# A change to a kernel

A Trainium2 kernel in raw Bass. Each change is traced through the code before it is run; then its result is given, and at the end why.

## The inputs

From the reference program:

~~~python
kernel_name = 'mk_recurrent_d1_jaxref_r8_e7a584'
_drawn_inputs = setup_inputs
def setup_inputs(seed: int=0):
    np.random.seed(seed)
    _w = jnp.asarray
    def _L0_attn_setup():
        import jax, jax.numpy as jnp
        import numpy as np
        DIM = 512
        N_HEADS = 32
        HEAD_DIM = DIM // N_HEADS
        key = jax.random.key(seed)
        k0, k1, k2, k3, k4 = jax.random.split(key, 5)
        B, T = (2, 256)
        x = jax.random.normal(k0, (B, T, DIM), dtype=jnp.float32)
        s = 1.0 / np.sqrt(DIM)
        wq = jax.random.normal(k1, (DIM, DIM), dtype=jnp.float32) * s
        wk = jax.random.normal(k2, (DIM, HEAD_DIM), dtype=jnp.float32) * s
        wv = jax.random.normal(k3, (DIM, HEAD_DIM), dtype=jnp.float32) * s
        wo = jax.random.normal(k4, (DIM, DIM), dtype=jnp.float32) * s
        return {'x': x, 'wq': wq, 'wk': wk, 'wv': wv, 'wo': wo}
    _L0_attn_in = _L0_attn_setup()
    def _L0_ffn_setup():
        import jax, jax.numpy as jnp
        import numpy as np
        THRESHOLD = 3.0
        def _ste_quant_rows(a):
            scale = jnp.max(jnp.abs(a), axis=-1, keepdims=True) / 127.0
            scale = jnp.maximum(scale, 1e-08)
            q = jnp.clip(jnp.round(a / scale), -127.0, 127.0) * scale
            return a + jax.lax.stop_gradient(q - a)
        def _linear8bit(x, W, b):
            col_max = jnp.max(jnp.abs(x), axis=tuple(range(x.ndim - 1)))
            outlier = col_max > THRESHOLD
            x_in = jnp.where(outlier, 0.0, x)
            x_out = jnp.where(outlier, x, 0.0)
            y = _ste_quant_rows(x_in) @ _ste_quant_rows(W).T
            y = y + x_out @ W.T + b
            return y
        key = jax.random.key(seed)
        k1, k2, k3, k4, k5 = jax.random.split(key, 5)
        dim1, dim2 = (512, 2048)
        x = jax.random.normal(k1, (4, 256, dim1), dtype=jnp.float32)
        W1 = jax.random.normal(k2, (dim2, dim1), dtype=jnp.float32) * 0.02
        b1 = jax.random.normal(k3, (dim2,), dtype=jnp.float32) * 0.01
        W2 = jax.random.normal(k4, (dim1, dim2), dtype=jnp.float32) * 0.02
        b2 = jax.random.normal(k5, (dim1,), dtype=jnp.float32) * 0.01
        return {'x': x, 'W1': W1, 'b1': b1, 'W2': W2, 'b2': b2}
    _L0_ffn_in = _L0_ffn_setup()
    _d = {'L0_attn_x': _L0_attn_in['x'], 'L0_attn_wq': _L0_attn_in['wq'], 'L0_attn_wk': _L0_attn_in['wk'], 'L0_attn_wv': _L0_attn_in['wv'], 'L0_attn_wo': _L0_attn_in['wo'], 'L0_ffn_W1': _L0_ffn_in['W1'], 'L0_ffn_b1': _L0_ffn_in['b1'], 'L0_ffn_W2': _L0_ffn_in['W2'], 'L0_ffn_b2': _L0_ffn_in['b2']}
    _x0 = _d['L0_attn_x']
    _d['L0_attn_x'] = jax.random.normal(jax.random.fold_in(jax.random.key(seed), 1), (4, 512, 512), dtype=_x0.dtype)
    del _x0
    return _d
def setup_inputs(seed=0):
    import zlib
    import numpy as np
    out = dict(_drawn_inputs(seed))
    spreads = {}
    factors = {'L0_ffn_b1': 64.0, 'L0_ffn_b2': 62.185}
    for name, (base, spread) in spreads.items():
        noise = np.random.default_rng([zlib.crc32(name.encode()), seed]).standard_normal(out[name].shape)
        drawn = base * np.exp(spread * noise) if base else spread * noise
        out[name] = jnp.asarray(drawn.astype(out[name].dtype))
    for name, factor in factors.items():
        out[name] = (out[name] * factor).astype(out[name].dtype)
    return out
~~~

## The kernel

This version passes the check below. Parts that the changes do not touch are left out, as marked.

~~~python
from contextlib import ExitStack
import concourse.bass as bass
from concourse import mybir
ALU = mybir.AluOpType
ACT = mybir.ActivationFunctionType
AX_X = mybir.AxisListType.X
F32 = mybir.dt.float32
F32R = mybir.dt.float32r
BF16 = mybir.dt.bfloat16
P = 128
BANK = 512
LN_EPS = 1e-5
# ... lines 13 to 15 left out
MAGIC = 12582912.0
SPARE, RUN, STEP = 100, 5, 2.0 ** 25
def block_layernorm_attention_ffn(nc, x, wq, wk, wv, wo, W1, b1, W2, b2, out):
    B, T, D = x.shape
    HD = wk.shape[1]
    H = D // HD
    F = W1.shape[0]
    N = B * T
    KT = D // P
    NT = N // P
    QT = T // P
    FT = F // P
    HPF = P // HD
    U = B * KT
    NPAIR = HPF // 2
# ... lines 31 to 39 left out
    w1q_d = nc.dram_tensor("w1_rounded_scratch", (2, P, D), F32, kind="Internal").ap()
    w2p_d = nc.dram_tensor("w2_parts_scratch", (FT, 2, P, D), F32, kind="Internal").ap()
    with ExitStack() as whole:
        def sem(name):
            return whole.enter_context(nc.semaphore(name))
        def sb_in(ctx):
            return lambda name, shape, dt=F32: ctx.enter_context(nc.sbuf_tensor(name, shape, dt))
        sb = sb_in(whole)
        ps = whole.enter_context(nc.psum_tensor("ps", [P, 8, BANK], F32))
        ident = sb("ident", [P, P])
        magic_row = sb("magic_row", [P, D])
        inlier_row = sb("inlier_row", [P, D])
        b1_col = sb("b1_col", [P, FT])
        big_h = sb("big_h", [P, KT, N], F32R)
        big_l = sb("big_l", [P, KT, N], F32R)
# ... lines 55 to 57 left out
        ob = sb("projected_rows", [P, 2, D])
        w1t_0 = sb("w1t_first", [P, D])
# ... lines 60 to 63 left out
        sa = sb_in(attn_ctx)
        woh = sa("woh", [P, KT, D], F32R)
        wol = sa("wol", [P, KT, D], F32R)
        km = sa("km", [P, B, 2, T], F32R)
        ks = sa("ks", [P, B, 2, T], F32R)
        vones = sa("vones", [P, B, QT, 2 * HD])
        stack = [sa("stack0", [P, NPAIR, T], F32R)]
        later_q = sa("later_q", [P, P])
        def fill_spare(i):
            spare = slice(6 * HD, P)
# ... lines 74 to 94 stand in the diff
        sd = sp_("sd", [P, NT])
        rstd = sp_("rstd", [P, NT])
        nt_ = sp_("newton", [P, NT])
        shift = sp_("shift", [P, NT])
# ... lines 99 to 109 stand in the diff
        s_wload = {n: sem(f"{n}_loaded") for n in ("wo", "wkv", "b1")}
        s_wq = sem("wq_loaded")
        s_wkvz = sem("wkv_zeroed")
        s_pool = sem("pool_step")
        s_const = sem("constants_ready")
# ... lines 115 to 120 left out
        s_pa = sem("a_bank_full")
        s_pah = sem("a_bank_high_taken")
        s_paf = sem("a_bank_free")
        s_tl = sem("rows_low_ready")
        s_wh = sem("weights_high_ready")
        s_wl = sem("weights_low_ready")
        s_qkv = sem("qkv_issued")
        s_magc = sem("column_magic_ready")
        s_z = sem("spare_rows_filled")
        s_kz = sem("later_keys_marked")
        s_ks = sem("score_keys_ready")
        s_sq = [[sem(f"stack{i}_queries{hp}") for hp in range(NPAIR)] for i in range(3)]
        def stack_queries(sp, u):
            b, f = divmod(u, KT)
            tok = slice(T * b, T * (b + 1))
            for hp in range(NPAIR):
                src = slice(2 * HD * hp, 2 * HD * (hp + 1))
                for n, part in enumerate((big_h, big_l, big_h)):
# ... lines 139 to 155 stand in the diff
            return rows[:, :, :].rearrange("p k (o n) -> p k o n", o=1).broadcast_to([P, KT, 6, HD])
        def tiles_of(part):
            if part < 2:
                return slice(QT // 2 * part, QT // 2 * (part + 1))
# ... lines 160 to 165 stand in the diff
                def load_rows(g):
                    if g == 0:
# ... lines 168 to 180 left out
                for g in range(B):
# ... lines 182 to 184 left out
                    if g + 2 <= B:
                        sp.wait_ge(s_xns, 16 * (g + 1))
                        sp.wait_ge(s_pa, a_at[("t", g, KT - 1)] + 1)
                        if g + 2 < B:
                            load_rows(g + 2)
                        else:
                            sp.dma_start(wo_in, wo.rearrange("(k p) n -> p k n", p=P)).then_inc(s_wload["wo"], 16)
                    if g == 1:
                        sp.wait_ge(s_paf, a_at[("q", 0, 0)] + 1)
                        stack_queries(sp, 0)
# ... lines 195 to 205 stand in the diff
                nc.gpsimd.affine_select(out=ident[:, :], in_=ident[:, :], compare_op=ALU.is_equal, fill=0.0,
                                        base=0, pattern=[[-1, P]], channel_multiplier=1).then_inc(s_const, 1)
                scale = float(HD) ** -0.5
# ... lines 209 to 216 stand in the diff
                    step(nc.gpsimd.affine_select(out=band[:, :], in_=band[:, :], compare_op=ALU.is_ge,
                                                 fill=0.0, base=-lo, pattern=[[0, 1]], channel_multiplier=1))
                    step(nc.gpsimd.affine_select(out=band[:, :], in_=band[:, :], compare_op=ALU.is_ge,
# ... lines 220 to 222 left out
                nc.gpsimd.memset(vones[:, :, :, :], 1.0).then_inc(s_const, 1)
                nc.gpsimd.memset(ones_b[:, :], 1.0)
                pool.wait_ge(s_const, 1)
                nc.gpsimd.tensor_copy(ident_b[:, :], ident[:, :]).then_inc(s_const, 1)
                def steps_along(tile, values):
# ... lines 228 to 232 left out
                    step(nc.gpsimd.affine_select(out=tile[:, :], in_=tile[:, :], compare_op=ALU.is_ge, fill=0.0,
                                                 base=-SPARE, pattern=[[0, P]], channel_multiplier=1))
                steps_along(later_q, [STEP ** -s for s in range(RUN)] + [0.0])
# ... lines 236 to 254 stand in the diff
                def deviation(part):
                    act.wait_ge(s_ve, part + 1)
                    r = tiles_of(part)
                    nc.scalar.activation(sd[:, r], ve[:, r], ACT.Sqrt).then_inc(s_sd, 1)
                def normalize(g):
                    act.wait_ge(s_sh, g + 1)
                    for i in range(QT * g, QT * (g + 1) if g else QT // 2):
                        rows = xa[:, i % (2 * QT), :]
                        nc.scalar.activation(rows, rows, ACT.Identity, bias=shift[:, i:i + 1],
                                             scale=rstd[:, i:i + 1]).then_inc(s_xn, 1)
# ... lines 265 to 277 left out
                for kind, g, k in a_order:
                    if kind == "t":
# ... lines 280 to 282 left out
                        if g == 0 and k == KT - 1:
                            for w in range(KT // 2, KT):
                                nc.scalar.copy(wqh[:, w, :], wq_in[w]).then_inc(s_wh, 1)
                        if k == KT - 1 and g + 1 < B:
                            deviation(g + 2)
                    if kind == "kv":
                        n = a_at[("kv", g, 0)]
# ... lines 290 to 305 stand in the diff
                def step(ins):
                    steps[0] += 1
                    ins.then_inc(s_dve, 1)
                    dve.wait_ge(s_dve, steps[0])
                def layernorm(part):
# ... lines 311 to 328 left out
                    if part != 1:
                        nc.vector.scalar_tensor_tensor(out=shift[:, r], in0=mv[:, r, 0], scalar=-1.0, in1=rstd[:, r],
                                                       op0=ALU.mult, op1=ALU.mult).then_inc(s_sh, 1)
                    else:
                        dve.wait_ge(s_xn, QT // 2)
                        for i in range(QT // 2, QT):
                            nc.vector.tensor_scalar(xa[:, i, :], xa[:, i, :], mv[:, i, 0:1], rstd[:, i:i + 1],
                                                    ALU.subtract, ALU.mult).then_inc(s_xn, 1)
# ... lines 337 to 346 stand in the diff
                weight_low(wkvl[:, :, 7 * HD:P], wv_in[:, :, :], wkvh[:, :, 7 * HD:P], 2)
                for k in range(KT // 2):
                    weight_low(wql[:, k, :], wq_in[k], wqh[:, k, :], 3 + k)
                for kind, g, k in a_order:
                    n = a_at[(kind, g, k)]
                    if kind == "t":
                        dve.wait_ge(s_pah, high_at[("t", g, k)] + 1)
                        if g >= 2:
                            dve.wait_ge(s_qkv, g - 1)
                        nc.vector.tensor_tensor(xtl[g % 2][:, k, :], ps[:, n % 8, :],
                                                xth[g % 2][:, k, :].bitcast(F32), ALU.subtract).then_inc(s_tl, 1)
                        if g == 0 and k == KT - 1:
                            for w in range(KT // 2, KT):
                                weight_low(wql[:, w, :], wq_in[w], wqh[:, w, :], 3 + w)
# ... lines 361 to 386 stand in the diff
                                              ps[:, n % 8, :].rearrange("p (j c) -> p j c", c=P)[:, :, P - HD:P]
                                              ).then_inc(s_paf, 1)
                    if kind == "b1":
                        dve.wait_ge(s_pa, n + 1)
                        nc.vector.tensor_copy(b1_col[:, :], ps[:, n % 8, 0:FT]).then_inc(s_paf, 1)
                        dve.wait_ge(s_const, ALL_READY)
                        step(nc.vector.tensor_reduce(colm[:, :], colmax[:, :, :], AX_X, ALU.max))
                        step(nc.vector.tensor_scalar(magc[:, :], colm[:, :], THRESHOLD, MAGIC, ALU.is_le,
                                                     ALU.mult))
                        for c in range(KT):
# ... lines 397 to 408 stand in the diff
                def bank(use):
                    n = a_at[use]
                    if n >= 8:
# ... lines 412 to 425 stand in the diff
                    dst = bank((kind, g, k))
                    if kind == "t":
                        if g == 0:
                            if k:
                                continue
                            for j in range(QT):
                                pe.wait_ge(s_xn, j + 1)
                                for f in range(KT):
                                    last = nc.tensor.transpose(ps[:, f, P * j:P * (j + 1)], xa[:, j, P * f:P * (f + 1)],
                                                               ident[:, :])
                                    if j == QT - 1:
                                        last.then_inc(s_pa, 1)
# ... lines 438 to 443 left out
                        last.then_inc(s_pa, 1)
                    if kind == "kv":
                        if g == 0:
                            pe.wait_ge(s_wkvz, 2)
                            pe.wait_ge(s_wl, 2)
                        three(dst, lambda k: wkvh[:, k, :], lambda k: wkvl[:, k, :],
                              lambda k: xh[:, k, :], lambda k: xl[:, k, :],
                              ready=KT * g + 1).then_inc(s_pa, 1)
                    if kind == "q":
                        c = slice(P * k, P * (k + 1))
                        three(dst, lambda k: wqh[:, k, c], lambda k: wql[:, k, c],
# ... lines 455 to 461 stand in the diff
                            if j == QT - 2:
                                last.then_inc(s_qkv, 1)
                        last.then_inc(s_pa, 1)
# ... lines 465 to 480 stand in the diff
        ta = sa("ta", [P, T // 32, 32])
        tb = sa("tb", [P, T // 32, 32])
        rec = sa("rec", [P, 2, T // 32])
# ... lines 484 to 489 left out
        tail_rows = sa("tail_rows", [P, 2, D])
        w1_rec = sa("w1_rec", [P, 2])
        xs = sa("xs", [P, 3])
        MAXB, STB, PVB, MISCB = (0, 1, 2), (3, 4, 5), 6, 7
# ... lines 494 to 496 left out
        PIECES = [[(0, True, 0, 2)], [(1, False, 0, 2), (1, True, 0, 2)], [(2, False, 0, 2)],
                  [(2, True, 0, 2), (3, True, 0, 2)], [(3, False, 0, 1)], [(3, False, 1, 1)]]
        BANKS = [(0, 0, 1), (0, 1, 1), (0, 2, 1), (0, 3, 1), (1, 0, 1), (1, 1, 1), (1, 2, 1), (1, 3, 1),
                 (2, 0, 2), (2, 2, 2), (3, 0, 4)]
        NB = len(BANKS)
# ... lines 502 to 547 left out
        MAX_AT = 3
        STEPS = CH * (U + 3) + LAG
        PV_AT = {11: (0, 0), 16: (0, 1), 22: (1, 0), 27: (1, 1)}
# ... lines 551 to 556 stand in the diff
        EVENLY = (3, 7, 12, 16)
        PROJECT_AT = spread_over([(j, EVENLY) for j in range(QT)])
        PROJECT_NEXT_TO_LAST = spread_over([(0, EVENLY), (1, EVENLY), (2, (0, 2, 4, 6)), (2, (8, 10, 12, 14))])
# ... lines 560 to 569 left out
        def projected(g, after=0):
# ... lines 571 to 586 left out
        def tail_tile(g, after=0):
# ... lines 588 to 607 left out
        def ring_free(engine, use):
            if use:
                kind, i = use
# ... lines 611 to 623 left out
        with nc.Block() as block:
# ... lines 625 to 630 left out
            def quantize_x(dve, i, part):
                if part == 0:
# ... lines 633 to 635 left out
                    nc.vector.tensor_reduce(xs[:, 0:1], xm[:, :], AX_X, ALU.max,
                                            apply_absolute_value=True).then_inc(s_xst, 1)
# ... lines 638 to 644 left out
                if part == 3:
                    dve.wait_ge(s_xst, 3 * i + 3)
                    nc.vector.scalar_tensor_tensor(out=xm[:, :], in0=xi[:, :], scalar=xs[:, 0:1],
                                                   in1=magic_row[:, :], op0=ALU.mult,
                                                   op1=ALU.add).then_inc(s_xt, 1)
            @block.sync
            def _(sp):
# ... lines 652 to 657 stand in the diff
                        sp.wait_ge(s_z, u + 1)
                    sp.wait_ge(s_mh, u + 1)
                    sp.dma_start(stack[u % 3][6 * HD:6 * HD + 4, :, :].bitcast(F32),
# ... lines 661 to 705 left out
            @block.gpsimd
            def _(pool):
# ... lines 708 to 715 stand in the diff
                            pool.wait_ge(s_xes, 16 * u)
                        nc.gpsimd.tensor_tensor(xm[:, :], xi[:, :], inlier_row[:, :],
                                                ALU.mult).then_inc(s_xm, 1)
                    u = unit_at(g, XROUND_AT)
                    if u >= 0:
                        pool.wait_ge(s_xt, u + 1)
                        nc.gpsimd.tensor_tensor(xm[:, :], xm[:, :], magic_row[:, :],
                                                ALU.subtract).then_inc(s_xr, 1)
# ... lines 724 to 735 left out
                    if u >= 0:
                        pool.wait_ge(s_ah, u + 1)
                        nc.gpsimd.tensor_tensor(attended(big_l, u), tb[:, :, :].rearrange("p a b -> p (a b)"),
                                                attended(big_h, u).bitcast(F32), ALU.subtract).then_inc(s_al, 1)
                    u, s_ = scored(g)
                    p, i = divmod(s_, NB)
                    if u >= 0 and s_ < 2 * NB and i + 1 in KT_END:
                        kt = KT_END.index(i + 1)
                        pool.wait_ge(s_exp, 2 * NB * u + NB * p + KT_END[kt])
# ... lines 745 to 747 left out
                        nc.gpsimd.affine_select(out=d, in_=d, compare_op=ALU.is_ge, fill=0.0, base=0,
                                                pattern=[[0, NPAIR], [1, P]],
# ... lines 750 to 762 stand in the diff
                        o = P_OFF[kt] + h0 * w
                        nc.scalar.activation(probs[p][:, o:o + nh * w], ps[:, STB[n % NST], 0:nh * w],
# ... lines 765 to 792 left out
            def _(dve):
                steps = [0]
                def step(ins, wait=True):
                    steps[0] += 1
                    ins.then_inc(s_d2, 1)
                    if wait:
                        dve.wait_ge(s_d2, steps[0])
# ... lines 800 to 820 left out
                for g in range(STEPS):
                    if g < CH * U:
# ... lines 823 to 831 left out
                        else:
                            qt, _, p0, npar = PIECES[m][0]
# ... lines 834 to 854 left out
                    if unit_at(g, W1_SCALE_AT) == U - 1:
                        dve.wait_ge(s_w1n[0], 16)
                        nc.vector.tensor_reduce(w1_rec[:, 0:1], xi[:, :], AX_X, ALU.max,
                                                apply_absolute_value=True).then_inc(s_w1st, 1)
# ... lines 859 to 867 left out
                    if unit_at(g, W2_SCALE_AT) == U - 1:
                        dve.wait_ge(s_w2p, 16)
                        nc.vector.tensor_reduce(cst[:, 2:3], probs[0][:, 0:F], AX_X, ALU.max,
                                                apply_absolute_value=True).then_inc(s_w2st, 1)
# ... lines 872 to 876 left out
                    if unit_at(g, W1_LOW_AT) == U - 1:
                        dve.wait_ge(s_w1hi, 1)
                        dve.wait_ge(s_sm[(U - 1) % 3], 16 * ((U - 1) // 3 + 1))
                        nc.vector.tensor_tensor(flat[1], ps[:, STB[0], :], flat[0].bitcast(F32),
                                                ALU.subtract).then_inc(s_w1lo, 1)
                    if maximized(g, 0) >= 0:
# ... lines 883 to 887 left out
                        nc.vector.tensor_copy(high.bitcast(F32R), whole).then_inc(s_rh, 1)
                        dve.wait_ge(s_rh, u + 1)
# ... lines 890 to 898 stand in the diff
                        pe.wait_ge(s_sq[u % 3][hp], 16 * 3 * (u // 3 + 1))
                    bank, before = ring_at["p", n]
                    ring_free(pe, before)
                    bank, o = ps[:, bank, :], 0
                    for qt, own, p0, npar in PIECES[m]:
                        rows = slice(0, P if own else 6 * HD)
# ... lines 905 to 914 left out
                def scores(u, s):
                    p, i = divmod(s, NB)
                    kt, h0, nh = BANKS[i]
                    w = T - P * kt
# ... lines 919 to 924 stand in the diff
                                           ks[:, u // KT, p, P * kt:P * (kt + 1)],
# ... lines 926 to 931 stand in the diff
                        pe.wait_ge(s_msk, masked_count(u, p, kt))
                        w = T - P * kt
                        for j in range(NPAIR):
                            o = P_OFF[kt] + j * w
                            ins = nc.tensor.matmul(ps[32 * j:32 * j + 32, PVB, P * kt:T],
                                                   vones[:, u // KT, kt, :], probs[p][:, o:o + w],
                                                   start=(kt == 0), stop=(kt == QT - 1))
                    ins.then_inc(s_pv, 1)
                def misc_bank(use):
                    before = [o for o in misc[:misc_at[use]] if bank_of(o) == bank_of(use)]
                    if before:
                        kind, i, j = before[-1]
# ... lines 944 to 964 left out
                def maxima(u):
# ... lines 966 to 972 left out
                    for qt in range(QT):
                        last = nc.tensor.transpose(dst[0:2 * HPF, P * qt:P * (qt + 1)],
                                                   row_hl[:, u % 2, qt, :, :].rearrange("p n h -> p (n h)"),
                                                   ident[:, :])
                    last.then_inc(s_mt, 1)
# ... lines 978 to 983 stand in the diff
                    for at, (p, group) in PV_AT.items():
                        if unit_at(g, at) >= 0:
# ... lines 986 to 1052 left out
        HB, SQ = 4, 32
# ... lines 1054 to 1134 left out
        with nc.Block() as block:
# ... lines 1136 to 1143 left out
            def _(sp):
# ... lines 1145 to 1159 left out
                def load_w1_turned(f):
                    sp.wait_ge(s_w1k[f % 2], X_LOADED + 16 * (f // 2))
                    for b in range(HB):
                        rows = w1q_d[f % 2, :, :].rearrange("(a i) (b n) -> b i a n", a=HB, b=HB)[b]
# ... lines 1164 to 1758 left out
~~~

## The check

Each version is built for the chip and then run in the instruction-level simulator with its race detector on. The run must end, and the outputs must be finite and agree with the reference within bounds. A version can fail by a data race, a semaphore race, a deadlock, NaN or inf, wrong values, a read of memory that it has not written, or a refusal by the build. The simulator fills memory that was never written with NaN and refuses most reads of bytes that still belong to an earlier tile. The race detector takes semaphore waits and drains, with what follows from them, as order. Queue order serves between TensorE's matmuls and transposes, except in the row-tile case below; on another engine it does not order a compute instruction's write after an earlier compute instruction's read, whatever the distance. It also counts as data races, when nothing orders them, two engines on one PSUM bank and 32-partition quadrant, reads included; two matmuls from different row tiles of one tiling mode into one bank and quadrant; and two Pool instructions in which different Q7 cores both read or both write the same 16 partitions, the cores being counted from each operand's start partition. A wait on an engine's compute instruction covers its earlier compute instructions. Most reads of SBUF or PSUM bytes last written under another tensor's name are refused, padding included.

## Change 1, to the kernel above

~~~diff
--- before.py
+++ after.py
@@ -74,21 +74,27 @@
             return nc.gpsimd.tensor_copy(stack[i][spare, :, :].rearrange("r h (j k) -> r (h j) k", k=P),
                                          later_q[spare, :].rearrange("r (o k) -> r o k", o=1)
                                          .broadcast_to([P - 6 * HD, NPAIR * QT, P]))
+        cols = sa("cols", [P, 4])
+        later_k = sa("later_k", [P, P])
+        ones_b = sa("ones_b", [P, P], BF16)
+        until_scored = ExitStack()
+        su = sb_in(until_scored)
+        wqh = su("wqh", [P, KT, D], F32R)
+        wql = su("wql", [P, KT, D], F32R)
+        xth = [su(f"xth{i}", [P, KT, BANK], F32R) for i in range(2)]
+        xtl_1 = su("xtl1", [P, KT, BANK], F32R)
         prep = ExitStack()
         sp_ = sb_in(prep)
+        xtl = [sp_("xtl0", [P, KT, BANK], F32R), xtl_1]
         ident_b = sp_("ident_b", [P, P], BF16)
-        ones_b = sp_("ones_b", [P, P], BF16)
         xa = sp_("xa", [P, 2 * QT, D])
         wk_in = sp_("wk_in", [P, KT, HD])
         wv_in = sp_("wv_in", [P, KT, HD])
-        wqh = sp_("wqh", [P, KT, D], F32R)
-        wql = sp_("wql", [P, KT, D], F32R)
         wkvh, wkvl = w1h_0, w1l_0
-        xth = [sp_(f"xth{i}", [P, KT, BANK], F32R) for i in range(2)]
-        xtl = [sp_(f"xtl{i}", [P, KT, BANK], F32R) for i in range(2)]
         wq_in = [ob[:, 0, :], ob[:, 1, :], w1t_0[:, :], magic_row[:, :]]
         wo_in = xa[:, 0:KT, :]
-        kvf, kvh, kvl = ob[:, 0, :], ob[:, 1, :], w1t_0[:, :]
+        kvf, kvh = ob[:, 0, :], ob[:, 1, :]
+        diag = w1t_0[:, 0:KT * P // 2].bitcast(BF16).rearrange("p (c k) -> p c k", k=P)
         bnst = sp_("bnst", [P, NT, 6])
         mv = sp_("mv", [P, NT, 2])
         ve = sp_("ve", [P, NT])
@@ -99,11 +105,8 @@
         colmax = sp_("colmax", [P, KT, B])
         colm = sp_("colm", [P, KT])
         magc = sp_("magc", [P, KT])
-        diag = sp_("diag", [P, KT, P], BF16)
-        cols = sp_("cols", [P, 6])
         band = sp_("band", [P, 1])
         b1_in = sp_("b1_in", [FT, P])
-        later_k = sp_("later_k", [P, P])
         s_x0 = [sem(f"x_tile{j}_loaded_then_later_stage") for j in range(QT)]
         X_LOADED = 16
         s_x = [None] + [sem(f"x_loaded{g}") for g in range(1, B)]
@@ -139,17 +142,21 @@
                     sp.dma_start(stack[u % 3][2 * HD * n:2 * HD * (n + 1), hp, :].bitcast(F32),
                                  part[src, f, tok].bitcast(F32)).then_inc(s_sq[u % 3][hp], 16)
         a_order = [("t", 0, k) for k in range(KT)]
-        for g in range(B):
-            a_order += [("kv", g, 0), ("q", g, 0)]
-            if g + 1 < B:
-                a_order += [("q", g, k) for k in range(1, 3)]
-                a_order += [("t", g + 1, k) for k in range(KT)]
-                a_order += [("q", g, k) for k in range(3, KT)] + [("v", g, 0)]
+        for g in range(B - 1):
+            at = 3 if g + 2 < B else 2
+            a_order += [("kv", g, 0)] + [("q", g, k) for k in range(at)]
+            a_order += [("t", g + 1, k) for k in range(KT)]
+            if g + 2 < B:
+                a_order += [("q", g, 3), ("v", g, 0)]
             else:
-                a_order += [("q", g, k) for k in range(1, KT - 2)] + [("v", g, 0), ("b1", 0, 0)]
-                a_order += [("q", g, KT - 2), ("magic", 0, 0), ("q", g, KT - 1)]
-        a_at = {use: n for n, use in enumerate(a_order)}
-        high_at = {use: n for n, use in enumerate(u for u in a_order if u[0] in ("t", "kv", "q"))}
+                a_order += [("q", g, 2), ("v", g, 0), ("b1", 0, 0), ("q", g, 3)]
+        LAST = B - 1
+        late = [("magic", 0, 0), ("kv", LAST, 0), ("q", LAST, 0), ("q", LAST, 1), ("v", LAST, 0),
+                ("q", LAST, 2), ("q", LAST, 3)]
+        a_at = {use: n for n, use in enumerate(a_order + late)}
+        high_at = {use: n for n, use in enumerate([u for u in a_order if u[0] in ("t", "kv", "q")] + late)}
+        def late_low_count(k):
+            return len(a_order) + k + 1
         def keys_of(weights):
             return weights[:, :, 0:6 * HD].rearrange("p k (c n) -> p k c n", n=HD)
         def repeated(rows):
@@ -160,6 +167,30 @@
             return slice(QT * (part - 1), QT * part)
         def rows_of(g):
             return slice(QT * (g % 2), QT * (g % 2 + 1))
+        pool_steps = [0]
+        def score_keys(pool, g):
+            low = slice(4 * HD, 6 * HD)
+            pool.wait_ge(s_pah, high_at[("kv", g, 0)] + 1)
+            pool_steps[0] += 1
+            nc.gpsimd.tensor_tensor(kvh[low, :], kvf[low, :], kvh[low, :], ALU.subtract).then_inc(s_pool, 1)
+            pool.wait_ge(s_pool, pool_steps[0])
+            for p in range(2):
+                pool_steps[0] += 1
+                nc.gpsimd.tensor_tensor(km[:, g, p, :], kvh, cols[:, p:p + 1].broadcast_to([P, T]),
+                                        ALU.mult).then_inc(s_pool, 1)
+            pool.wait_ge(s_pool, pool_steps[0])
+            for p in range(2):
+                nc.gpsimd.tensor_tensor(ks[:, g, p, :], km[:, g, p, :].bitcast(F32),
+                                        cols[:, 2 + p:3 + p].broadcast_to([P, T]), ALU.add).then_inc(s_ks, 1)
+            pool.wait_ge(s_ks, 2 * (g + 1))
+            for p in range(2):
+                nc.gpsimd.tensor_copy(km[6 * HD:P, g, p, :].rearrange("r (j k) -> r j k", k=P),
+                                      later_k[6 * HD:P, :].rearrange("r (o k) -> r o k", o=1)
+                                      .broadcast_to([P - 6 * HD, QT, P])).then_inc(s_kz, 1)
+        def product(pe, dst, n, lh, ll, rh, rl):
+            k, part = divmod(n, 3)
+            left, right = ((lh, rh), (lh, rl), (ll, rh))[part]
+            return nc.tensor.matmul(dst, left(k), right(k), start=(n == 0), stop=(n == 3 * KT - 1))
         with nc.Block() as block:
             @block.sync
             def _(sp):
@@ -195,11 +226,10 @@
                 sp.wait_ge(s_xns, 16 * B)
             @block.gpsimd
             def _(pool):
-                steps = [0]
                 def step(ins):
-                    steps[0] += 1
+                    pool_steps[0] += 1
                     ins.then_inc(s_pool, 1)
-                    pool.wait_ge(s_pool, steps[0])
+                    pool.wait_ge(s_pool, pool_steps[0])
                 nc.gpsimd.memset(wkvh[:, :, 6 * HD:7 * HD].bitcast(F32), 0.0).then_inc(s_wkvz, 1)
                 nc.gpsimd.memset(wkvl[:, :, 6 * HD:7 * HD].bitcast(F32), 0.0).then_inc(s_wkvz, 1)
                 step(nc.gpsimd.memset(ident[:, :], 1.0))
@@ -209,8 +239,8 @@
                 bands = []
                 for p in range(2):
                     bands += [(p, HD * p, HD, scale), (p, 2 * HD + HD * p, HD, scale),
-                              (2 + p, 4 * HD + HD * p, HD, scale),
-                              (4 + p, 6 * HD + p, 1, -1.0), (4 + p, 6 * HD + 2 + p, 1, -1.0)]
+                              (p, 4 * HD + HD * p, HD, scale),
+                              (2 + p, 6 * HD + p, 1, -1.0), (2 + p, 6 * HD + 2 + p, 1, -1.0)]
                 step(nc.gpsimd.memset(cols[:, :], 0.0))
                 for n, lo, size, v in bands:
                     step(nc.gpsimd.memset(band[:, :], v))
@@ -236,19 +266,14 @@
                 steps_along(later_k, [-STEP ** t for t in range(RUN + 1)])
                 fill_spare(0).then_inc(s_z, 1)
                 pool.wait_ge(s_z, 1)
-                for g in range(B):
-                    pool.wait_ge(s_paf, a_at[("kv", g, 0)] + 1)
-                    if g:
-                        pool.wait_ge(s_kz, 2 * g)
-                    for p in range(2):
-                        nc.gpsimd.tensor_tensor(ks[:, g, p, :], km[:, g, p, :].bitcast(F32),
-                                                cols[:, 4 + p:5 + p].broadcast_to([P, T]), ALU.add).then_inc(s_ks, 1)
-                    pool.wait_ge(s_ks, 2 * (g + 1))
-                    for p in range(2):
-                        nc.gpsimd.tensor_copy(km[6 * HD:P, g, p, :].rearrange("r (j k) -> r j k", k=P),
-                                              later_k[6 * HD:P, :].rearrange("r (o k) -> r o k", o=1)
-                                              .broadcast_to([P - 6 * HD, QT, P])).then_inc(s_kz, 1)
-                pool.wait_ge(s_kz, 2 * B)
+                for g in range(B - 1):
+                    score_keys(pool, g)
+                for k in range(KT):
+                    pool.wait_ge(s_wh, 2 + KT + k + 1)
+                    nc.gpsimd.tensor_tensor(wol[:, k, :], wo_in[:, k, :], woh[:, k, :].bitcast(F32),
+                                            ALU.subtract).then_inc(s_wl, 1)
+                pool.wait_ge(s_wl, 2 + KT + KT)
+                pool.wait_ge(s_kz, 2 * (B - 1))
             IDENT_READY, COLS_READY, ALL_READY = 1, 2, 3
             @block.scalar
             def _(act):
@@ -290,16 +315,18 @@
                         act.wait_ge(s_pa, n + 1)
                         act.wait_ge(s_wl, 2 + KT)
                         if g:
-                            act.wait_ge(s_paf, a_at[("v", g - 1, 0)] + 1)
+                            act.wait_ge(s_pa, a_at[("v", g - 1, 0)] + 1)
+                            act.wait_ge(s_ks, 2 * g)
                         nc.scalar.copy(kvf, ps[:, n % 8, :])
                         nc.scalar.copy(kvh.bitcast(F32R), ps[:, n % 8, :]).then_inc(s_pah, 1)
                         if g + 1 < B:
                             normalize(g + 1)
                     if kind == "q":
                         high(("q", g, k), big_h[:, k, T * g:T * (g + 1)])
-                    if kind == "b1":
+                    if (kind, g, k) in (("t", LAST, KT - 1), ("q", LAST - 1, 2)):
                         act.wait_ge(s_wload["wo"], 16)
-                        nc.scalar.copy(woh[:, :, :], wo_in).then_inc(s_wh, 1)
+                        for w in ((0, 1) if kind == "t" else (2, 3)):
+                            nc.scalar.copy(woh[:, w, :], wo_in[:, w, :]).then_inc(s_wh, 1)
             @block.vector
             def _(dve):
                 steps = [0]
@@ -337,10 +364,10 @@
                 def weight_low(dst, src, hi, n):
                     dve.wait_ge(s_wh, n)
                     nc.vector.tensor_tensor(dst, src, hi.bitcast(F32), ALU.subtract).then_inc(s_wl, 1)
-                def low(use, dst, hi):
+                def low(use, dst, hi, freed):
                     n = a_at[use]
                     dve.wait_ge(s_pah, high_at[use] + 1)
-                    nc.vector.tensor_tensor(dst, ps[:, n % 8, :], hi.bitcast(F32), ALU.subtract).then_inc(s_paf, 1)
+                    nc.vector.tensor_tensor(dst, ps[:, n % 8, :], hi.bitcast(F32), ALU.subtract).then_inc(s_paf, freed)
                 layernorm(0)
                 layernorm(1)
                 weight_low(keys_of(wkvl), repeated(wk_in), keys_of(wkvh), 1)
@@ -361,26 +388,13 @@
                         if k == KT - 1:
                             if g + 1 < B:
                                 layernorm(g + 2)
-                            for j in range(KT):
-                                nc.vector.tensor_reduce(colmax[:, j, g:g + 1], ps[:, a_at[("t", g, j)] % 8, :], AX_X,
-                                                        ALU.max, apply_absolute_value=True).then_inc(s_paf, 1)
-                    if kind == "kv":
-                        if g == 0:
-                            dve.wait_ge(s_const, COLS_READY)
-                        dve.wait_ge(s_pah, high_at[("kv", g, 0)] + 1)
-                        if g:
-                            dve.wait_ge(s_pa, a_at[("v", g - 1, 0)] + 1)
-                        step(nc.vector.tensor_tensor(kvl, kvf, kvh, ALU.subtract))
-                        for p in range(2):
-                            step(nc.vector.tensor_scalar(km[:, g, p, :], kvh, cols[:, p:p + 1], None,
-                                                         ALU.mult))
-                            ins = nc.vector.scalar_tensor_tensor(out=km[:, g, p, :], in0=kvl,
-                                                                 scalar=cols[:, 2 + p:3 + p],
-                                                                 in1=km[:, g, p, :].bitcast(F32),
-                                                                 op0=ALU.mult, op1=ALU.add)
-                        ins.then_inc(s_paf, 1)
+                            for j in range(0, KT, 2):
+                                first = a_at[("t", g, j)] % 8
+                                nc.vector.tensor_reduce(colmax[:, j:j + 2, g], ps[:, first:first + 2, :], AX_X,
+                                                        ALU.max, apply_absolute_value=True).then_inc(s_paf, 2)
                     if kind == "q":
-                        low(("q", g, k), big_l[:, k, T * g:T * (g + 1)], big_h[:, k, T * g:T * (g + 1)])
+                        low(("q", g, k), big_l[:, k, T * g:T * (g + 1)], big_h[:, k, T * g:T * (g + 1)],
+                            2 if k == 0 else 1)
                     if kind == "v":
                         dve.wait_ge(s_pa, n + 1)
                         nc.vector.tensor_copy(vones[:, g, :, 0:HD],
@@ -397,12 +411,6 @@
                             last = nc.vector.tensor_scalar(diag[:, c, :], ident_b[:, :], magc[:, c:c + 1], None,
                                                            ALU.mult)
                         last.then_inc(s_magc, 1)
-                        weight_low(wol[:, :, :], wo_in, woh[:, :, :], 3 + KT)
-                    if kind == "magic":
-                        dve.wait_ge(s_pa, n + 1)
-                        nc.vector.tensor_copy(magic_row[:, :], ps[:, n % 8, :]).then_inc(s_paf, 1)
-                        dve.wait_ge(s_paf, n + 1)
-                        step(nc.vector.tensor_scalar(inlier_row[:, :], magic_row[:, :], 0.0, None, ALU.is_gt))
             @block.tensor
             def _(pe):
                 pe.wait_ge(s_const, IDENT_READY)
@@ -412,14 +420,12 @@
                         pe.wait_ge(s_paf, n - 7)
                     return ps[:, n % 8, :]
                 def three(dst, lh, ll, rh, rl, ready=None, weights=None):
-                    for k in range(KT):
-                        if ready is not None:
-                            pe.wait_ge(s_tl, ready + k)
-                        if weights is not None:
-                            pe.wait_ge(s_wl, weights + k)
-                        nc.tensor.matmul(dst, lh(k), rh(k), start=(k == 0), stop=False)
-                        nc.tensor.matmul(dst, lh(k), rl(k), start=False, stop=False)
-                        last = nc.tensor.matmul(dst, ll(k), rh(k), start=False, stop=(k == KT - 1))
+                    for n in range(3 * KT):
+                        if n % 3 == 0 and ready is not None:
+                            pe.wait_ge(s_tl, ready + n // 3)
+                        if n % 3 == 0 and weights is not None:
+                            pe.wait_ge(s_wl, weights + n // 3)
+                        last = product(pe, dst, n, lh, ll, rh, rl)
                     return last
                 for kind, g, k in a_order:
                     xh, xl = xth[g % 2], xtl[g % 2]
@@ -455,7 +461,7 @@
                               lambda k: xh[:, k, :], lambda k: xl[:, k, :],
                               weights=2 + 1 if g == 0 and k == 0 else None).then_inc(s_pa, 1)
                     if kind == "v":
-                        pe.wait_ge(s_paf, a_at[("kv", g, 0)] + 1)
+                        pe.wait_ge(s_pah, high_at[("kv", g, 0)] + 1)
                         for j in range(QT):
                             last = nc.tensor.transpose(dst[:, P * j:P * (j + 1)], kvf[:, P * j:P * (j + 1)],
                                                        ident[:, :])
@@ -465,16 +471,11 @@
                     if kind == "b1":
                         pe.wait_ge(s_wload["b1"], 16)
                         nc.tensor.transpose(dst[:, 0:FT], b1_in[:, :], ident[0:FT, 0:FT]).then_inc(s_pa, 1)
-                    if kind == "magic":
-                        pe.wait_ge(s_magc, 1)
-                        for c in range(KT):
-                            last = nc.tensor.matmul(dst[:, P * c:P * (c + 1)], ones_b[:, :], diag[:, c, :],
-                                                    start=True, stop=True)
-                        last.then_inc(s_pa, 1)
         prep.close()
-        stack += [sa(f"stack{i}", [P, NPAIR, T], F32R) for i in (1, 2)]
+        until_scored.close()
         NP_ = NPAIR * sum(T - P * k for k in range(QT))
         probs = [sa(f"probs{p}", [P, NP_]) for p in range(2)]
+        stack += [sa(f"stack{i}", [P, NPAIR, T], F32R) for i in (1, 2)]
         P_OFF = [NPAIR * sum(T - P * j for j in range(k)) for k in range(QT)]
         rowmax = sa("rowmax", [P, 2, QT + 2, HPF])
         row_hl = sa("row_hl", [P, 2, QT, 2, HPF])
@@ -551,6 +552,13 @@
         NORM_AT = {19: 0, 27: 1, 30: 2, 33: 3}
         SHARE_AT, HIGH_AT, LOW_AT = 30, 34, 33
         XLOAD_AT, XMASK_AT, XSCALE_AT, XROUND_AT, XBACK_AT, XSTORE_AT = -1, 15, 21, 25, 26, 30
+        LATE_AT = {("kv", LAST, 0): 0, ("q", LAST, 0): 6, ("q", LAST, 1): 12, ("v", LAST, 0): 18,
+                   ("q", LAST, 2): 18, ("q", LAST, 3): 24}
+        LATE_STEPS = 3 * KT // 2
+        LATE_BANK = {("magic", 0, 0): STB[2], ("kv", LAST, 0): PVB, ("q", LAST, 0): STB[2], ("q", LAST, 1): STB[1],
+                     ("v", LAST, 0): PVB, ("q", LAST, 2): STB[0], ("q", LAST, 3): PVB}
+        def late_row(k):
+            return tail_rows[:, k % 2, :]
         T0 = 2 * CH + 4 - LAG
         def spread_over(windows):
             return {T0 + CH * w + at: (j, k) for j, (w, steps) in enumerate(windows) for k, at in enumerate(steps)}
@@ -652,6 +660,8 @@
                 def queries(u):
                     if u >= 3:
                         sp.wait_ge(s_st, 2 * NB * (u - 2))
+                    if u >= KT * LAST:
+                        sp.wait_ge(s_paf, late_low_count(KT - 1))
                     stack_queries(sp, u)
                 def maxima(u):
                     if u < 3:
@@ -708,8 +718,16 @@
                 for i in (1, 2):
                     fill_spare(i).then_inc(s_z, 1)
                     pool.wait_ge(s_z, i + 1)
+                score_keys(pool, LAST)
+                for k in range(KT):
+                    pool.wait_ge(s_pah, high_at[("q", LAST, k)] + 1)
+                    rows = slice(T * LAST, T * (LAST + 1))
+                    nc.gpsimd.tensor_tensor(big_l[:, k, rows], late_row(k), big_h[:, k, rows].bitcast(F32),
+                                            ALU.subtract).then_inc(s_paf, 1)
                 for g in range(STEPS):
                     u = unit_at(g, XMASK_AT)
+                    if u == 0:
+                        pool.wait_ge(s_pah, high_at[("magic", 0, 0)] + 1)
                     if u >= 0:
                         pool.wait_ge(s_xl, 16 * (u + 1))
                         if u:
@@ -750,13 +768,39 @@
                                                 channel_multiplier=-1).then_inc(s_msk, 1)
             @block.scalar
             def _(act):
+                def late_evicted(use):
+                    kind, _, k = use
+                    act.wait_ge(s_pa, a_at[use] + 1)
+                    full = ps[:, LATE_BANK[use], :]
+                    if kind == "magic":
+                        nc.scalar.copy(magic_row[:, :], full)
+                        nc.scalar.mul(inlier_row[:, :], full, 1.0 / MAGIC).then_inc(s_pah, 1)
+                    if kind == "kv":
+                        nc.scalar.copy(kvf, full)
+                        nc.scalar.copy(kvh.bitcast(F32R), full).then_inc(s_pah, 1)
+                    if kind == "q":
+                        if k >= 2:
+                            act.wait_ge(s_paf, late_low_count(k - 2))
+                        nc.scalar.copy(late_row(k), full)
+                        nc.scalar.copy(big_h[:, k, T * LAST:T * (LAST + 1)], full).then_inc(s_pah, 1)
+                    if kind == "v":
+                        nc.scalar.copy(vones[:, LAST, :, 0:HD],
+                                       full.rearrange("p (j c) -> p j c", c=P)[:, :, P - HD:P]).then_inc(s_pah, 1)
                 for g in range(STEPS):
+                    if g == 1:
+                        late_evicted(("magic", 0, 0))
+                    for use, at in LATE_AT.items():
+                        if g == at + (1 if use[0] == "v" else LATE_STEPS):
+                            late_evicted(use)
                     u, s_ = scored(g)
                     if 0 <= u < U and s_ < 2 * NB:
                         n = 2 * NB * u + s_
                         p, i = divmod(s_, NB)
                         kt, h0, nh = BANKS[i]
                         w = T - P * kt
+                        if n == NB:
+                            act.wait_ge(s_kz, 2 * B)
+                            act.wait_ge(s_paf, late_low_count(KT - 1))
                         act.wait_ge(s_st, n + 1)
                         if u:
                             act.wait_ge(s_pv, pv_count(u - 1, p, group_of(kt)))
@@ -890,9 +934,43 @@
                         nc.vector.tensor_tensor(row_hl[:, u % 2, :, 1, :], whole, high, ALU.subtract).then_inc(s_rl, 1)
             @block.tensor
             def _(pe):
+                def late_products(g):
+                    if g == 0:
+                        pe.wait_ge(s_magc, 1)
+                        for c in range(KT):
+                            last = nc.tensor.matmul(ps[:, LATE_BANK["magic", 0, 0], P * c:P * (c + 1)], ones_b[:, :],
+                                                    diag[:, c, :], start=True, stop=True)
+                        last.then_inc(s_pa, 1)
+                    for use, at in LATE_AT.items():
+                        kind, _, k = use
+                        dst = ps[:, LATE_BANK[use], :]
+                        if kind == "v" and g == at:
+                            pe.wait_ge(s_pah, high_at[("kv", LAST, 0)] + 1)
+                            for j in range(QT):
+                                last = nc.tensor.transpose(dst[:, P * j:P * (j + 1)], kvf[:, P * j:P * (j + 1)],
+                                                           ident[:, :])
+                            last.then_inc(s_pa, 1)
+                        if kind in ("kv", "q") and at <= g < at + LATE_STEPS:
+                            if use == ("q", LAST, 0) and g == at:
+                                pe.wait_ge(s_pah, high_at[("magic", 0, 0)] + 1)
+                            if use == ("q", LAST, 3) and g == at:
+                                pe.wait_ge(s_pah, high_at[("v", LAST, 0)] + 1)
+                            c = slice(P * k, P * (k + 1))
+                            for n in range(2 * (g - at), 2 * (g - at) + 2):
+                                if kind == "kv":
+                                    last = product(pe, dst, n, lambda k: wkvh[:, k, :], lambda k: wkvl[:, k, :],
+                                                   lambda k: xth[LAST % 2][:, k, :], lambda k: xtl[LAST % 2][:, k, :])
+                                else:
+                                    last = product(pe, dst, n, lambda k: wqh[:, k, c], lambda k: wql[:, k, c],
+                                                   lambda k: xth[LAST % 2][:, k, :], lambda k: xtl[LAST % 2][:, k, :])
+                            if g == at + LATE_STEPS - 1:
+                                last.then_inc(s_pa, 1)
                 def max_piece(u, c):
                     hp, m = divmod(c, 6)
                     n = CH * u + c
+                    if c == 0 and u == KT * LAST:
+                        pe.wait_ge(s_ks, 2 * B)
+                        pe.wait_ge(s_kz, 2 * B)
                     if c == 0 and u < 3:
                         pe.wait_ge(s_z, u + 1)
                     if m == 0:
@@ -919,6 +997,8 @@
                     n = 2 * NB * u + s
                     if s == 0:
                         pe.wait_ge(s_sm[u % 3], 16 * (u // 3 + 1))
+                    if n == 0:
+                        pe.wait_ge(s_pah, high_at[("q", LAST, 2)] + 1)
                     if n >= NST:
                         pe.wait_ge(s_exp, n - NST + 1)
                     ins = nc.tensor.matmul(ps[:, STB[n % NST], 0:nh * w].rearrange("p (h q) -> p h q", h=nh),
@@ -926,6 +1006,8 @@
                                            stack[u % 3][:, h0:h0 + nh, P * kt:T], start=True, stop=True)
                     ins.then_inc(s_st, 1)
                 def pv(u, p, group):
+                    if group == 0 and 2 * u + p == 0:
+                        pe.wait_ge(s_pah, high_at[("q", LAST, 3)] + 1)
                     if group == 0 and 2 * u + p:
                         pe.wait_ge(s_pvf, 2 * u + p)
                     for kt in GROUPS[group]:
@@ -978,6 +1060,7 @@
                 for g in range(STEPS):
                     if g < CH * U:
                         max_piece(*divmod(g, CH))
+                    late_products(g)
                     u, s_ = scored(g)
                     if 0 <= u < U and s_ < 2 * NB:
                         scores(u, s_)
~~~

### Trace

1. Hunks in order.
 - Allocation: `cols` shrinks to 4 columns. `later_k` and `ones_b` move to `sa`. `wqh`, `wql`, `xth`, `xtl1` go to a new stack `until_scored`; `xtl0` stays in `prep`. `kvl` is dropped, and `diag` becomes a BF16 view of `w1t_0`.
 - Order: `a_order` loses group 3's kv/q/v and magic, which become `late`.
 - Pool: `score_keys` replaces the DVE key work, using `s_pool`, `s_ks`, `s_kz`. Pool also makes `wol`.
 - ACT: waits before `kvf`, and `woh` split in four.
 - DVE: `low(..., freed)`, paired colmax reduces, no kv or magic branch.
 - PE: `product`, v waits `s_pah`, no magic.
 - Closing: `prep.close()`, `until_scored.close()`, then `probs`, `stack1/2` allocated in swapped order.
 - Second block: `LATE_AT`, `LATE_BANK`, late products on PE, evictions on ACT, lows and keys on Pool, extra waits.

2. Sizes: D = 512, HD = 16, H = 32, T = 512, B = 4, KT = 4, QT = 4, HPF = 8, NPAIR = 4, U = 16, LAST = 3. `diag` is `w1t_0[:, 0:256]` in F32, bitcast to 512 BF16 elements: 4 × 128, legal. `w1t_0` also served as `wq_in[2]`, read by `weight_low` for w = 2 on the same DVE long before `magc`, and by ACT's `wqh` copy before that DVE read (`s_wh`). DVE's `step(...)` waits on `s_dve` before the diag writes cover its own earlier reads. That closes the WAR.

3. Does the PSUM credit count hold? `bank` waits `s_paf >= n - 7`. The order is t0 (0–3); g=0: kv 4, q0–q2 5–7, t1 8–11, q3 12, v 13; g=1: kv 14, q 15–17, t2 18–21, q3 22, v 23; g=2: kv 24, q0 25, q1 26, t3 27–30, q2 31, v 32, b1 33, q3 34. Length 35.
 DVE increments, in its order: t group gives 2+2, q0 gives 2 (standing for kv and q0), others 1. After t0: 4. kv gives nothing, q0 brings 6, then 7, 8. t1 use n = 8 needs 1, and so on. `s_paf` at n+1 after use n holds everywhere except kv, whose bank is freed with q0. kv's bank 4 is next used at n = 12, needing 5, which DVE reaches only through q0's +2 in one increment: 4 to 6. ACT's kv read precedes q0's `s_pah` on one engine, whose wait covers earlier ones. For kv 14, use 22 needs 15; count 14 goes to 16. For kv 24, use 32 needs 25. Good.

4. Paired reduces: `first` for t0 is 0, 2; t1 at 8, 10 is 0, 2; t2 at 18, 20 is 2, 4; t3 at 27, 29 is 3, 5, then `first:first+2` is 3–4 and 5–6. No pair crosses bank 7. Output `colmax[:, j:j+2, g]` is [P,2]; input [P,2,512] reduced along X. Shapes agree. The t copies on ACT read these banks first and DVE waited `s_pah`. The reads need t complete; `s_pah` implies it.

5. `high_at`: a_order's t, kv, q number 16 + 3 + 12 = 31, then late: magic 31, kv 32, q0 33, q1 34, v 35, q2 36, q3 37. ACT must increment `s_pah` in that order. Evictions: magic at step 1; kv at 0+6·... LATE_STEPS = 3·4//2 = 6, so kv at 6, q0 at 12, q1 at 18, v at 18+1 = 19, q2 at 24, q3 at 30. Order matches. PE's `s_pa` order: magic at step 0 (n = 35), kv last at step 5 (36), q0 at 11, q1 at 17, v at 18, q2 at 23, q3 at 29. `a_at` matches: kv 36, q0 37, q1 38, v 39, q2 40, q3 41.

6. `late_low_count(k)` = 35 + k + 1. First-block `s_paf` total: 16 + per-q 3·5 = 15, + v 3 + b1 1 = 35, provided v and b1 each add one, as shown. Pool adds 1 per late q: 36–39. Consistent. Mixed engines on `s_paf` are separated by the block end.

7. `score_keys(g)` on Pool: waits kv's `s_pah`, subtracts on `low = 64:96` in place into `kvh`, a two-quadrant-legal start of 64. SBUF only. Then `km = kvh*cols[p]`. `kvh` partitions 64–95 now hold low part; cols band for 4·HD uses p. Is the raw `ob[:,1,:]` F32 `kvh` a problem? ACT writes it `.bitcast(F32R)`, rounded; low part is full F32 but `km` is F32R output. Partition copies 6*HD = 96 start, legal. Is there a conflict between the `ks` add reading `km[96:]` and the tensor_copy writing it? `pool.wait_ge(s_ks, 2*(g+1))` orders it. `cols` readiness is on the same Pool queue, through `step` waits.

8. Does ACT overwrite `kvf`/`kvh` safely? For g ≥ 1 it waits `s_pa` of v(g-1), PE's read of `kvf`, and `s_ks >= 2*g`: both ks adds of g-1, issued after a wait for both km writes, so all `kvf`/`kvh` reads are done. `kvh` WAR is closed. In the late eviction `kvf` for LAST has no wait, but the first block ended. `ob` writers in the second block lie in left-out lines (projected rows, placed by T0 = 2·CH+4−LAG); the first such writes must follow Pool's read at kv. CH = 24 by six pieces × four pairs, so T0 is about 50 less LAG, an offset that `projected` counts from a later step still, while v reads `kvf` at step 18.

9. `wol` on Pool: waits `s_wh >= 2+KT+k+1` = 7..10. `s_wh` before: 2 for wkv, 4 for wq, then 4 for `woh`. At t(3,3) ACT copies w = 0, 1, at q(2,2) w = 2, 3. `wo_in` is `xa[:, 0:4]`; loaded at g = 2 after `s_xns` and t. But rows for group 2 use `xa` i % 8 in 0–3; the SP wait at g = 2 is `s_pa` of t(2,3), so those reads are finished. `s_wl` shared between DVE (2+4) and Pool: DVE's six precede? Pool's wait chain: `s_wh >= 7` follows ACT's `s_wl >= 6` at kv 0. Ordered.

10. Is `score_keys` on Pool able to deadlock? Pool order: keys 0, 1, 2, then wol. ACT waits on keys g-1 only at kv g. No cycle: PE's v waits `s_pah` and, through `bank`, `s_paf`, and neither waits for the keys of its own group.

11. Now memory of the late inputs. `until_scored` is a stack opened after the long-lived `sa` tensors and before `prep`; both are closed, then `probs` (each NP_ = 4·(512+384+256+128) = 5120 floats, 20480 B) and `stack1/2` (8192 B each) land on these bytes. `wqh` 8 KiB, `wql` 8 KiB, `xth0` 8 KiB, `xth1` 8 KiB, `xtl1` 8 KiB: 40960 B in all, and `probs` take exactly 40960 B. So `stack1` begins at the former `xtl0`. LAST % 2 = 1, so late products read `xth1` and `xtl1`, all within `probs`. They are read in the second block under their old names, written last under these. Legal while no `probs` write comes first.

12. First `probs` writes: ACT's exp of unit 0. `n == NB` waits `s_kz >= 8` and `s_paf >= 39`. For n < 11, p = 0, it writes `probs[0]`, bytes 0–20479: `wqh`, `wql` and half of `xth0`. Does that beat q3's reads of `wqh`/`wql` on PE at steps 24–29? Exp n waits `s_st >= n+1`, and `scores` come on PE later than its products if `scored(g)` starts after step 29. `scores` for n == 0 wait `s_pah >= high_at[q2]+1` only, not q3. STEPS = CH(U+3)+LAG, and T0's formula suggests the score of unit 0 begins around CH + something; `scored` is left out. At 24 the earliest PE order matters: `max_piece`, `late_products`, `scores` at one g. q2's eviction is at ACT step 24, and `n == 0` needs it.

13. Could scoring begin before step 30? `PV_AT = {11: (0,0), ...}` and `pv` for unit 0 waits q3's `s_pah` at 37+1, on PVB. `NORM_AT`, T0 and the `s_sm` wait (row maxima by DMA) put scores after unit 0's 24 maxima. STB[0] carries q2 and is used by n = 0, PVB carries q3 and is guarded in `pv`; STB[1] and STB[2], q1 and q0, are covered by q2's later eviction. That selective guarding fits scores overlapping q3's last steps. If scores started at g = 24, exp of n = 1 would overwrite `wqh` under q3's reads. A score at the same step follows that step's product on PE, but products of later steps would still read. Lines for `scored` are unseen, so this stays a possibility; MAX pieces end at step 23, maxima transposes and DMA follow by LAG.

14. Does `probs[1]` hold? It covers the rest of `xth0`, `xth1`, `xtl1`; guarded at n == 11 by all q3 lows (`s_paf` 39), which imply q3's products done. ACT needs its own q3 eviction at step 30 before n = 11: with two scores a step or fewer, 11 exps take enough steps only if scoring starts near 25 or later. ACT at step g checks evictions before exp, so with `s_paf` 39 waited at n = 11 at step ≥ 30 there is no self-deadlock.

15. PE self-deadlock: `scores` n == 0 waits q2's eviction; ACT does it at step 24 after earlier exp waits, of which there are none. `pv` waits q3, ACT step 30; `PV_AT` 11 after the unit's start, later than 30. Late q0 waits magic, ACT step 1. Late q3 at step 24 waits v's eviction, step 19. Late v at step 18 waits kv's at ACT step 6. PVB uses: kv 0–5, v 18, q3 24–29, each evicted. v overwriting PVB after kv's eviction: waited. Fine.

16. MAXB 0–2 and ring use: `ring_free` could use STB or PVB banks for maxima ("p" ring); `ring_at["p", n]` is left out. MISCB 7 is free of late work.

17. `late_row(k)` is `tail_rows[:, k%2]`; `k >= 2` waits Pool's low of k-2. `tail_rows` lies past `probs` and stacks. `big_l` written by Pool, read by SP `stack_queries` for u ≥ 12 after `s_paf` 39. `inlier_row` = magic/MAGIC by `mul` gives 0 or 1 if 1/MAGIC rounds so: MAGIC = 1.5·2^23, reciprocal in fp32 times MAGIC may be 1 ± 1 ulp. The reciprocal of 1.5 is 0.6666667 rounded up, 11184811/2^24; times 1.5 is 16777216.5/2^24, a tie between 1 and the next float 1+2^-23? The product is 1+2^-25, nearest 1. Exact.

18. `magic_row` for Pool: u == 0 waits `s_pah >= 32`; Pool already passed higher counts. DVE's use of `magic_row` follows `s_xst`, fed from `xm` by Pool. `wq_in[3]` readers finished in the first block.

19. Weights `wkvh`, `wkvl` = `w1h_0`, `w1l_0`, read late on PE steps 0–5; later writers are ACT's maxima copies into `mhl`, rows of `w1l_0`, from step 28 on, and the W1 work from u == U-1 on. `vones[:, LAST]` is ordered by `s_pah` long before unit 12's pv.

20. Weighing: counts, banks, aliases and values close. The riskiest access is exp of n < 11 into `probs[0]` over `wqh`/`wql` while q3's products run; it is held off by PE queue order if scores start after step 29, and the `n == NB` wait for the second half agrees with that layout. The forecast is a pass, with residual risk in the unseen `scored` timing.

Verdict before the run: it passes the check (chance of passing: 69 in 100).

### Result

The version failed with a data race.

~~~text
RaceCondition: Single-core race (core 0)
WRITE(vones) without proper synchronization with prior op WRITE(vones) which is Pool instruction #51, but this WRITE is only synchronized with Pool instructions through #9.
Prior Instruction I-184 :  PL Memset wait:S[pool_step]>=42 out=[dt.float32@vones_set:[[512, 128], [1, 512]]] mode=Const constant=1065353216  update:S[constants_ready]++1
Current Instruction I-540 : DVE TensorCopy wait:S[a_bank_full]>=14 out=[dt.float32@vones_set:[[512, 128], [32, 4], [1, 16]]] in=[dt.float32@ps_set+2672:[[4096, 128], [128, 4], [1, 16]]]  update:S[a_bank_free]++1
Prior Instruction Traceback:
  File
~~~

## Trying a fix

The DVE copy waiting for `a_bank_full` 14 is `("v", 0, 0)`, use 13; the earlier write is Pool's #51, the `vones` memset behind `pool_step` 42 (2 + 10 bands × 4). DVE is ordered only through Pool's #9; the traceback is cut. Deleting DVE's `kv` branch removed `dve.wait_ge(s_const, COLS_READY)`, whose count 2 is this memset's. The v branch, where the bytes are written, must wait. Two kindred losses: deleted `step` waits separated group 3's `colmax` writes from `colm`'s read, so b1 needs `s_paf` 34; and without the pre-add `s_kz` wait, copies by Q7 cores 0–1 on partitions 96–127 can meet full-width `wol` or late `big_l` writes by cores 6–7, so `score_keys` must end waiting.

~~~diff
--- before.py
+++ after.py
@@ -188,4 +188,5 @@
                                       later_k[6 * HD:P, :].rearrange("r (o k) -> r o k", o=1)
                                       .broadcast_to([P - 6 * HD, QT, P])).then_inc(s_kz, 1)
+            pool.wait_ge(s_kz, 2 * (g + 1))
         def product(pe, dst, n, lh, ll, rh, rl):
             k, part = divmod(n, 3)
@@ -398,4 +399,6 @@
                     if kind == "v":
                         dve.wait_ge(s_pa, n + 1)
+                        if g == 0:
+                            dve.wait_ge(s_const, COLS_READY)
                         nc.vector.tensor_copy(vones[:, g, :, 0:HD],
                                               ps[:, n % 8, :].rearrange("p (j c) -> p j c", c=P)[:, :, P - HD:P]
@@ -404,4 +407,5 @@
                         dve.wait_ge(s_pa, n + 1)
                         nc.vector.tensor_copy(b1_col[:, :], ps[:, n % 8, 0:FT]).then_inc(s_paf, 1)
+                        dve.wait_ge(s_paf, n + 1)
                         dve.wait_ge(s_const, ALL_READY)
                         step(nc.vector.tensor_reduce(colm[:, :], colmax[:, :, :], AX_X, ALU.max))
~~~

Count 2 of `s_const` covers the memset, and Pool reaches it without DVE. At b1 DVE has itself posted 34 on `s_paf`, and each `score_keys(g)` has itself posted 2(g+1) on `s_kz`, so the added waits cannot deadlock. What remains is the second block: the unprinted `scored` timing against q3's reads of `wqh`, and left-out users of the borrowed buffers. That weighs against an otherwise likely pass. Chance of passing: 70 in 100.

The patched version passed the check.

The run confirms that the three waits together satisfy the check; it was not run on a chip. The `vones` wait cures the reported race; neither other wait was tested alone.

"b1 needs `s_paf` 34" is false: the last `colmax` reduces bring 31, so 34 also waits for the `b1_col` copy. "without the pre-add `s_kz` wait" misplaces the slip: the `s_pool` wait after the subtract in `score_keys` already covers what that wait ordered. `wol` lay before `pool.wait_ge(s_kz, 2 * (B - 1))`, now redundant, and Pool did not wait for group 3's copies before the late `big_l` writes.

## Why change 1 failed

The check sets the rule that decides: writes to the same bytes by two engines need order from semaphore waits or drains. The old wait was named for `cols`, but it stood ahead of every V copy on DVE and so protected them too. After its deletion, the wait on PE leads back only to early Pool instructions.

A chip can be harmed: the Trainium skill's overview says engines run in parallel and synchronise only through semaphores. If the memset landed last, V would become 1.0. Whether timing allows it is not run.

The trace in hindsight. Step 1 noted "no kv or magic branch" on DVE, yet no step listed all the waits that went with it. Step 7 settled `cols` readiness because the reads of `cols` moved to Pool, without asking what else `COLS_READY` had ordered. Step 19 looked only at "`vones[:, LAST]` is ordered by `s_pah`"; the g = 0 copy in the first block was never visited, so the pass that step 20 forecast was false. The memset's `.then_inc(s_const, 1)` and the order of the three `s_const` increments are all printed.

Step 4 checked shapes, banks and ACT's copies, but not the later read of `colmax` by DVE itself. Without the deleted `step(...)` waits, the wait for b1 (use 33) reaches back only to `s_paf` >= 26, short of the last reduces. The check takes semaphore waits and drains as order. The Trainium skill's VectorE page measured such a stale read between consecutive DVE ops and found that one op between removes it; three stand between here, so the chip need not go wrong.

Steps 7 and 9 also missed the check's rule on Q7 cores: cores are counted from each operand's start partition, so a slice that starts at partition 96 and a full-width write give the same partitions to different cores. Step 9 ordered `wol` against ACT and DVE, not against Pool's own key copies; step 17 ordered the late `big_l` writes only against SP's reads.

To carry over. When a block leaves an engine, list each wait deleted with it and every buffer access that the awaited increment covers. Then check the later accesses to those buffers, by the old engine and by engines ordered through it, whatever the constant's name suggests.
